# A change to a kernel

A Trainium2 kernel in raw Bass. Each change is traced through the code before it is run; then its result is given, and at the end why.

## The inputs

The reference program's inputs, by name, type and shape:

~~~text
x: float32 [64, 64, 256]
ctx_2048: float32 [64, 64, 256]
L0_xattn_Wg: float32 [32, 64]
L0_xattn_bg: float32 [32]
L0_xattn_Wtheta: float32 [32, 64]
L0_xattn_btheta: float32 [32]
L0_xattn_Wphi: float32 [32, 64]
L0_xattn_bphi: float32 [32]
L0_xattn_Wz: float32 [64, 32]
L0_xattn_bz: float32 [64]
L0_xattn_gamma: float32 [64]
L0_xattn_beta: float32 [64]
L1_xattn_ln1_w: float32 [256]
L1_xattn_ln1_b: float32 [256]
L1_xattn_ln2_w: float32 [256]
L1_xattn_ln2_b: float32 [256]
L1_xattn_maa_x: float32 [256]
L1_xattn_maa_w1: float32 [256, 160]
L1_xattn_maa_w2: float32 [5, 32, 256]
L1_xattn_maa_stack: float32 [5, 256]
L1_xattn_time_decay: float32 [256]
L1_xattn_decay_w1: float32 [256, 64]
L1_xattn_decay_w2: float32 [64, 256]
L1_xattn_faaaa: float32 [32, 8]
L1_xattn_Wr: float32 [256, 256]
L1_xattn_Wk: float32 [256, 256]
L1_xattn_Wv: float32 [256, 256]
L1_xattn_Wg: float32 [256, 256]
L1_xattn_Wo: float32 [256, 256]
L1_xattn_gn_w: float32 [256]
L1_xattn_gn_b: float32 [256]
L1_xattn_ffn_maa_k: float32 [256]
L1_xattn_ffn_maa_r: float32 [256]
L1_xattn_ffn_Wk: float32 [256, 256]
L1_xattn_ffn_Wr: float32 [256, 256]
L1_xattn_ffn_Wv: float32 [256, 256]
~~~

## The kernel

This version passes the check below. Parts that the changes do not touch are left out, as marked.

~~~python
from contextlib import ExitStack
import concourse.bass as bass
from concourse import mybir
F32 = mybir.dt.float32
ALU = mybir.AluOpType
ACT = mybir.ActivationFunctionType
AX = mybir.AxisListType
P = 128
WARM_0, WARM_1, WARM_A, WARM_B, WARM_C, WARM_D = 8, 2, 2, 2, 6, 17
B, C, T, CI = 64, 64, 256, 32
L, E, H, S = C, T, 32, 8
EPS = 1e-5
PAIRS = B // 2
QUADS = B // 4
NB = 8
CHUNKS = B // NB
TOK = NB * L
TILES = TOK // P
EC = E // P
L1 = L + 1
# ... lines 21 to 24 left out
WR, WK, WV, WG, WO, FK, FR, FV = range(8)
C_PROD, C_SELF, C_ONES, C_AVG, C_HALF, C_ID = 0, 8, 9, 10, 11, 12
ONES, AVG, HALF, ID = 0, 1, 2, 3
def wait(eng, sem, value):
    if isinstance(value, int) and value <= 0:
        return
    eng.wait_ge(sem, value)
def wait_apart(nc, dve, sem, value, spare):
    dve.wait_ge(sem, value)
    if not isinstance(value, int):
        nc.vector.memset(spare, 0.0)
def keep_warm(nc, lhs, rhs, bank, count):
    for _ in range(count):
        nc.tensor.matmul(bank[:, 0:T], lhs, rhs, start=True, stop=True)
def attention(nc, sem, t, d):
# ... lines 40 to 54 left out
    def inside(pi):
        return not isinstance(pi, int) or 0 <= pi < PAIRS
    ctx = ExitStack()
    with ctx:
# ... lines 59 to 82 left out
        def _(sp):
# ... lines 84 to 87 left out
            for dst, src in ((wg, d["Wg"]), (wzT, d["WzT"]), (bg, d["bg"]), (bz, d["bz"]), (bth, d["bth"]),
                             (bph[2 * CI:4 * CI, :], d["bph"])):
                sp.dma_start(dst[:, :], src).then_inc(s_w, 16)
# ... lines 91 to 103 left out
        def _(pool):
# ... lines 105 to 107 left out
            for dst, src in ((t["cst"][:, ONES:ID, :], d["cst"][:, C_ONES:C_ID, :]), (t["vec"], d["vec"]), (t["bnv"], d["bnv"]), (t["wsq"][:, 0:WO], d["wsq"][:, 0:WO]), (t["wsq"][:, FK:], d["wsq"][:, FK:]), (t["w1"], d["w1"]),
                             (t["w2"], d["w2"][0:P, :]), (t["dw1"], d["dw1"]), (t["s0"], d["s0"]),
                             (t["prev1"], d["prev1"]), (t["prev0"], d["prev0"])):
                pool.dma_start(dst[(slice(None),) * len(dst.shape)], src).then_inc(t["s_late"], 16)
            pool.dma_start(t["low_w"][0:MIX, :], d["w2"][P:P + MIX, :]).then_inc(t["s_late"], 16)
            pool.dma_start(t["low_w"][DEC:2 * DEC, :], d["dw2"]).then_inc(t["s_late"], 16)
            for e in range(S):
                rows = slice(HH * e, HH * e + HH)
                pool.dma_start(t["wsq"][rows, WO, :, :], d["wsq"][e:P:S, WO, :, :]).then_inc(t["s_late"], 16)
                pool.dma_start(t["gn_eh"][rows, :, :], d["vec"][e:P:S, GNW:GNB + 1, :]).then_inc(t["s_late"], 16)
            pool.wait_ge(t["s_late"], 16 * LATE)
            pool.wait_ge(s_cst, 16)
            first = t["cst"][:, ONES, 0:P:S]
            wv = t["wsq"][:, WV, :, :].rearrange("p c (g e) -> p (c g) e", e=S)
            wg = t["wsq"][:, WG, :, :].rearrange("p c (o h e) -> p (c o) h e", o=EC, e=S)
            s0 = t["s0"]
            idn = ident.rearrange("p (e h) -> p e h", e=S)
            nc.gpsimd.memset(t["pick"][:, :, :], 0.0).then_inc(s_pick, 1)
            nc.gpsimd.tensor_copy(t["turn_eh"][:, :, :], ident.rearrange("p (h e) -> p e h", e=S)).then_inc(s_pick, 1)
# ... lines 127 to 129 left out
            nc.gpsimd.tensor_copy(wg_eh[:, :, :].rearrange("p a (e h) -> p a h e", e=S), wg).then_inc(s_pick, 1)
# ... lines 131 to 134 left out
            for w_, at in ((2, 9), (1, 12)):
# ... lines 136 to 138 left out
                pool.wait_ge(s_pick, at + 3)
            nc.gpsimd.tensor_scalar(sum_v[:, :, 0], sum_v[:, :, 0], 1.0 / S, 1.0, ALU.mult, ALU.mult).then_inc(s_pick, 1)
            nc.gpsimd.tensor_scalar(sum_s[:, :, 0, :], sum_s[:, :, 0, :], 1.0 / S, 1.0, ALU.mult, ALU.mult).then_inc(s_pick, 1)
            nc.gpsimd.tensor_scalar(t["avg_eh"][:, :, :], sum_i[:, 0:1, :].broadcast_to([P, S, HH]), 1.0 / S, 1.0, ALU.mult, ALU.mult).then_inc(s_pick, 1)
            pool.wait_ge(s_pick, 18)
            nc.gpsimd.tensor_tensor(wv, wv, sum_v[:, :, 0:1].broadcast_to([P, EC * H, S]), ALU.subtract).then_inc(s_pick, 1)
            nc.gpsimd.tensor_tensor(s0[:, :, :, :], s0[:, :, :, :], sum_s[:, :, 0:1, :].broadcast_to([P, 2, S, B]), ALU.subtract).then_inc(s_pick, 1)
# ... lines 146 to 271 left out
        def _(dve):
# ... lines 273 to 276 left out
            def scale(pi, p, e):
# ... lines 278 to 281 left out
                for i in range(2):
                    nc.vector.tensor_scalar(pr[b][:, i, :], pr[b][:, i, :], ri[b][:, i:i + 1], None, ALU.mult).then_inc(s_scl, 1)
# ... lines 284 to 312 left out
            nc.vector.tensor_scalar(bgb[:, :], ones[:, :], bg[:, 0:1], None, ALU.mult).then_inc(s_bgb, 1)
# ... lines 314 to 322 left out
def norm_params(nc, sem, t):
# ... lines 324 to 326 left out
    with ctx:
# ... lines 328 to 352 left out
        def _(dve):
# ... lines 354 to 359 left out
            nc.vector.tensor_tensor(mv[:, 5:6], mv[:, 3:4], mv[:, 3:4], ALU.mult).then_inc(s_dev, 1)
# ... lines 361 to 366 left out
            nc.vector.tensor_tensor(t["bna"][:, :], mv[:, 6:7], t["bnv"][:, 0:1], ALU.mult).then_inc(s_par, 1)
            dve.wait_ge(s_par, 1)
            nc.vector.tensor_tensor(mv[:, 7:8], mv[:, 2:3], t["bna"][:, :], ALU.mult).then_inc(s_par, 1)
# ... lines 370 to 372 left out
def rwkv(nc, sem, t, d, out):
    wyz, cst, vec, wsq, low_w, xr_in = t["wyz"], t["cst"], t["vec"], t["wsq"], t["low_w"], t["x_chunk"]
    ident, ones_head, pick, gn_eh = cst[:, ID, :], cst[:, ONES, :], t["pick"], t["gn_eh"]
    turn_eh, avg_head = (t[x][:, :, :].rearrange("p e h -> p (e h)") for x in ("turn_eh", "avg_eh"))
    def col(v, c):
        return vec[:, v, c:c + 1]
    x_in, x_biased, z_ready = t["x_in"], sem("x_biased"), sem("z_ready")
    st1, mv1_s, ln1_var, ln1_rstd, zn_ready = sem("ln1_stats"), sem("ln1_moments"), sem("ln1_var"), sem("ln1_rstd"), sem("zn_ready")
    xn_ready, xprev, sx_ready, xm_ready = sem("xn_ready"), sem("xprev_ready"), sem("sx_ready"), sem("xm_ready")
    mix_tanh, mod_ready, x5_ready = sem("mix_tanh"), sem("modulated"), sem("x5_ready")
    dec_tanh, dec_done, dec_exp, w_ready = sem("decay_tanh"), sem("decay_done"), sem("decay_exp"), sem("w_ready")
    v_ready, k_ready, r_ready, gate_ready = sem("v_ready"), sem("k_ready"), sem("r_ready"), sem("gate_ready")
    a_done = sem("a_matmuls_done")
    v_spread = [sem("v_spread_0"), sem("v_spread_1")]
    ruk_ready, head_sum, bonus_ready = sem("ruk_ready"), sem("head_sum_done"), sem("bonus_ready")
    kv_ready, col_ready, scanned, prod_ready, prod_used, att_done = sem("kv_ready"), sem("col_ready"), sem("scanned"), sem("prod_ready"), sem("prod_used"), sem("att_done")
    att_copied, att_sq, var_ln, gn_rstd, gn_scaled, ag_ready = sem("att_copied"), sem("att_squared"), sem("var_ln"), sem("gn_rstd"), sem("att_scaled"), sem("att_gated")
    x1_ready, st2, mv2_s, ln2_var, ln2_rstd, zn2_ready = sem("x1_ready"), sem("ln2_stats"), sem("ln2_moments"), sem("ln2_var"), sem("ln2_rstd"), sem("zn2_ready")
    xn2_ready, xprev2, sx2_ready, xk_ready, xr_ready = sem("xn2_ready"), sem("xprev2_ready"), sem("sx2_ready"), sem("xk_ready"), sem("xr_ready")
# ... lines 392 to 399 stand in the diff
              "dec1": (dec_tanh, 1, 1), "h0": (bonus_ready, 1, 2), "h1": (bonus_ready, 2, 2),
              "v0": (v_ready, 1, 2), "v1": (v_ready, 2, 2), "k0": (k_ready, 1, 2), "k1": (k_ready, 2, 2),
              "r0": (r_ready, 1, 2), "r1": (r_ready, 2, 2), "g0": (gate_ready, 1, 2), "g1": (gate_ready, 2, 2)}
    for j in range(5):
        A_READ[f"w{j}a"], A_READ[f"w{j}b"] = (mod_ready, 2 * j + 1, 10), (mod_ready, 2 * j + 2, 10)
    NA, NA_COUNT = len(A_ORDER), len(A_COUNT)
    C_ORDER = ["var0", "var1", "o0", "o1", "T0", "T1", "k0", "k1", "r0", "r1", "v0", "v1"]
    C_READ = {"var0": (var_ln, 1, 2), "var1": (var_ln, 2, 2), "o0": (x1_ready, 1, 2), "o1": (x1_ready, 2, 2),
              "T0": (xn2_ready, 1, 2), "T1": (xn2_ready, 2, 2), "k0": (relu_ready, 1, 2), "k1": (relu_ready, 2, 2),
              "r0": (rr_ready, 1, 2), "r1": (rr_ready, 2, 2), "v0": (y_mid, 1, 2), "v1": (y_mid, 2, 2)}
    NC = len(C_ORDER)
    MIX_OF = [1, 2, 0, 3, 4]
    X5_READ_BY = ["dec1", "v1", "k1", "r1", "g1"]
    ctx = ExitStack()
    with ctx:
# ... lines 415 to 425 left out
        sx = sb("sx", [P, EC * NB, L])
        sx2 = sb("sx2", [P, EC * NB, L])
# ... lines 428 to 430 left out
        x5 = [sb(f"x5_{i}", [P, EC * NB, L]) for i in range(2)]
# ... lines 432 to 435 left out
        vb = [sb(f"vb_{h}", [P, S, TOK]) for h in range(2)]
        st = [sb(f"state_{q}", [P, 4, NB, L]) for q in range(2)]
        attc = sb("attc", [P, 2, TOK])
        bon = [sb(f"bonus_{h}", [P, TOK]) for h in range(2)]
# ... lines 440 to 443 left out
        kk = sb("kk", [P, EC, TOK])
        abank = [pb(f"ps_a{i}") for i in range(3)]
        cbank = [pb(f"ps_c{i}") for i in range(2)]
        w = [pb(f"ps_w{h}") for h in range(2)]
        att = pb("ps_att")
        block = ctx.enter_context(nc.Block())
        def bt(ap):
            return ap.rearrange("p (b t) -> p b t", t=L)
        def ab(name):
            return abank[A_ORDER.index(name) % 3]
        def wide(ap):
            return bt(ap).rearrange("p b (a t) -> p a b t", a=1).broadcast_to([P, 4, NB, L])
        def cb(name):
            return cbank[C_ORDER.index(name) % 2]
# ... lines 458 to 463 stand in the diff
        @block.sync
        def _(sp):
            def load_x(n):
                wait(sp, z_ready, n)
                sp.dma_start(xr_in[:, :, :], d["x"][bass.ds(n * TILES, TILES)].rearrange("a p f -> p a f")).then_inc(x_in, 16)
            def spread_v(n, h):
                sp.wait_ge(v_ready, n * 2 + h + 1)
                wait(sp, prod_used, n * 4 + 2 * h - 2)
                for i in range(S):
                    sp.dma_start(vb[h][i:P:S, :, :], v[h][:, :]).then_inc(v_spread[h], 16)
            def store(n):
                sp.wait_ge(out_ready, n * 2 + 2)
                sp.dma_start(out[bass.ds(n * TILES, TILES)].rearrange("a p f -> p a f"), y).then_inc(stored, 16)
            def body(n, c=True, a=True, x=True):
# ... lines 478 to 496 left out
        def _(pool):
            def rstd(n, var_sem, sem_out, src, dst):
                pool.wait_ge(var_sem, n * 2 + 2)
                nc.gpsimd.tensor_tensor(dst[:, 0, :], src[:, 0, :], t["mhalf"][:, :], ALU.pow).then_inc(sem_out, 1)
                pool.wait_ge(sem_out, n * 2 + 1)
                nc.gpsimd.tensor_tensor(dst[:, 1, :], src[:, 1, :], dst[:, 0, :], ALU.mult).then_inc(sem_out, 1)
            def prev(n, shift_sem, sem_out, src, dst):
                wait(pool, shift_sem, n)
                for c in range(EC):
                    nc.gpsimd.tensor_copy(dst[:, NB * c:NB * c + NB, 0], src[:, c, bass.ds(n * NB, NB)]).then_inc(sem_out, 1)
            def b_kv(n, p, h, q):
                if q == 0:
                    pool.wait_ge(v_spread[h], n * 16 * S + 16 * S)
                    pool.wait_ge(k_ready, n * 2 + h + 1)
                src = vb[h][:, q:S:2, :].rearrange("p e (b t) -> p e b t", t=L)
                wait(pool, prod_ready, n * 4 + 2 * h + q - 1)
                nc.gpsimd.tensor_tensor(st[q][:, :, :, 1:L], src[:, :, :, 0:L - 1], wide(k[p][h][:, :])[:, :, :, 0:L - 1],
                                        ALU.mult).then_inc(kv_ready, 1)
            def add_x(n, j):
                pool.wait_ge(mod_ready, n * 10 + 2 * j + 2)
                nc.gpsimd.tensor_tensor(x5[j % 2][:, :, :], x5[j % 2][:, :, :], xn[:, :, 1:L1], ALU.add).then_inc(x5_ready, 1)
            def body(n, p, a=True, b=True, c=True, z=True):
                q = 1 - p
                if a:
                    prev(n + 1, sx_ready, xprev, t["prev1"], xn)
                if c:
                    prev(n - 1, sx2_ready, xprev2, t["prev0"], xn2)
                if b:
                    b_kv(n, p, 0, 1)
                if a:
                    add_x(n + 1, 0)
                if b:
                    b_kv(n, p, 1, 0)
                if a:
                    add_x(n + 1, 1)
                if c:
# ... lines 533 to 540 stand in the diff
                    rstd(n + 2, ln1_var, ln1_rstd, ve1, rs1)
                if a:
                    b_kv(n + 1, q, 0, 0)
                    add_x(n + 1, 4)
            rstd(0, ln1_var, ln1_rstd, ve1, rs1)
            prev(0, sx_ready, xprev, t["prev1"], xn)
            rstd(1, ln1_var, ln1_rstd, ve1, rs1)
            for j in range(5):
                add_x(0, j)
            b_kv(0, 0, 0, 0)
            body(0, 0, c=False)
            with pool.Fori(1, CHUNKS - 4, 2) as n:
                body(n, 1)
                body(n + 1, 0)
            body(CHUNKS - 3, 1)
            body(CHUNKS - 2, 0, z=False)
            body(CHUNKS - 1, 1, a=False, z=False)
            body(CHUNKS, 0, a=False, b=False, z=False)
        @block.tensor
        def _(pe):
            def warm(count):
                keep_warm(nc, ident, cst[:, 0:2, :].rearrange("p a b -> p (a b)"), att, count)
            def a_bank(n, name):
# ... lines 564 to 573 stand in the diff
                g = C_ORDER.index(name)
                s, i, count = C_READ[C_ORDER[g - 2]]
                if s is y_mid:
                    pe.wait_ge(s, n * count + i)
                else:
                    pe.wait_ge(s, n * count + i)
                return cbank[g % 2]
            def turn(src, bank_of, n, c):
                bank = bank_of(n, f"T{c}")
                for m in range(TILES):
                    mm = nc.tensor.transpose(bank[:, P * m:P * m + P], src[:, E * m + P * c:E * m + P * c + P], ident)
                return mm
            def project(bank, weight, src, o):
                for c in range(EC):
                    mm = nc.tensor.matmul(bank[:, :], wsq[:, weight, c, P * o:P * o + P], src(c), start=(c == 0), stop=(c == EC - 1))
                return mm
            def a_turn(n):
                pe.wait_ge(zn_ready, n * TILES + TILES)
                for c in range(EC):
                    turn(zn, a_bank, n, c).then_inc(a_done, 1)
            def a_mix(n):
                pe.wait_ge(xm_ready, n * 2 + 2)
                for name, lo, hi in (("m0", 0, P), ("m1", P, P + MIX)):
                    bank = a_bank(n, name)
                    for c in range(EC):
                        mm = nc.tensor.matmul(bank[0:hi - lo, :], t["w1"][:, c, lo:hi], xm[:, TOK * c:TOK * c + TOK],
                                              start=(c == 0), stop=(c == EC - 1))
                    mm.then_inc(a_done, 1)
            def a_mod(n, j):
                i = MIX_OF[j]
                pe.wait_ge(mix_tanh, n * 2 + (2 if i == 4 else 1))
                for c, name in enumerate((f"w{j}a", f"w{j}b")):
                    bank = a_bank(n, name)
                    if i < 4:
                        lhs, rhs = t["w2"][MIX * i:MIX * i + MIX, P * c:P * c + P], t1[MIX * i:MIX * i + MIX, :]
                    else:
                        lhs, rhs = low_w[0:MIX, P * c:P * c + P], low_t[0:MIX, :]
                    nc.tensor.matmul(bank[:, :], lhs, rhs, start=True, stop=True).then_inc(a_done, 1)
            def x5_half(j):
                return lambda c: x5[j % 2][:, NB * c:NB * c + NB, :].rearrange("p b t -> p (b t)")
            def a_dec1(n):
                pe.wait_ge(x5_ready, n * 5 + 1)
                bank = a_bank(n, "dec1")
                for c in range(EC):
                    mm = nc.tensor.matmul(bank[DEC:2 * DEC, :], t["dw1"][:, c, :], x5_half(0)(c), start=(c == 0), stop=(c == EC - 1))
                mm.then_inc(a_done, 1)
            def a_dec2(n, h):
                pe.wait_ge(dec_tanh, n + 1)
                wait(pe, scanned, (n - 1) * 16 + 8 * h + 8)
                nc.tensor.matmul(bt(w[h][:, :])[:, :, 1:L], low_w[DEC:2 * DEC, P * h:P * h + P],
                                 bt(low_t[DEC:2 * DEC, :])[:, :, 0:L - 1], start=True, stop=True).then_inc(dec_done, 1)
            def a_proj(n, j, letter, weight):
                pe.wait_ge(x5_ready, n * 5 + j + 1)
                for o in range(EC):
# ... lines 628 to 640 stand in the diff
                    wait(pe, att_copied, n * 2 + h)
                for i in range(4):
                    mm = nc.tensor.matmul(att[32 * i:32 * i + 32, :], pick[:, q, :], vb[h][:, 2 * i + q, :],
                                          start=(q == 0), stop=False)
                mm.then_inc(prod_used, 1)
            def b_bonus(n, h):
                pe.wait_ge(bonus_ready, n * 2 + h + 1)
                nc.tensor.matmul(att[:, :], turn_eh, bon[h][:, :], start=False, stop=True).then_inc(att_done, 1)
            def c_var(n):
                for h in range(2):
                    pe.wait_ge(att_sq, n * 2 + h + 1)
                    nc.tensor.matmul(c_bank(n, f"var{h}")[:, :], avg_head, sq[h][:, :], start=True, stop=True).then_inc(c_done, 1)
            def rows(n, name, lhs, weight):
                i = int(name[1])
                bank = c_bank(n, name)
                for m in range(2):
                    for c in range(EC):
                        lo = P * (2 * i + m)
                        mm = nc.tensor.matmul(bank[:, E * m:E * m + E], lhs(c)[:, lo:lo + P], wsq[:, weight, c, :],
                                              start=(c == 0), stop=(c == EC - 1))
                mm.then_inc(c_done, 1)
            def c_out(n):
                pe.wait_ge(ag_ready, n * 2 + 2)
                for i in range(2):
                    bank = c_bank(n, f"o{i}")
                    for m in range(2):
                        lo = P * (2 * i + m)
                        z = wyz[:, bass.ds(n * TILES + 2 * i + m, 1), :].rearrange("p a f -> p (a f)")
                        nc.tensor.matmul(bank[:, E * m:E * m + E], ident, z, start=True, stop=False)
                        for c in range(EC):
                            mm = nc.tensor.matmul(bank[:, E * m:E * m + E], ag[:, c, lo:lo + P], wsq[:, WO, c, :],
                                                  start=False, stop=(c == EC - 1))
                    mm.then_inc(c_done, 1)
            def c_turn(n):
                pe.wait_ge(zn2_ready, n * TILES + TILES)
                for c in range(EC):
                    turn(zn2, c_bank, n, c).then_inc(c_done, 1)
            def c_key(n):
                pe.wait_ge(xk_ready, n * 2 + 2)
                for o in range(EC):
                    project(c_bank(n, f"k{o}"), FK, lambda c: zn2[:, TOK * c:TOK * c + TOK], o).then_inc(c_done, 1)
            def c_recept(n):
                pe.wait_ge(xr_ready, n * 2 + 2)
                rows(n, "r0", lambda c: xrr[:, c, :], FR)
                rows(n, "r1", lambda c: xrr[:, c, :], FR)
            def c_value(n):
                pe.wait_ge(kk_ready, n * 2 + 2)
# ... lines 688 to 709 stand in the diff
                    b_reduce(n, 0, 0)
                if a:
                    a_mod(n + 1, 2)
                    a_dec1(n + 1)
# ... lines 714 to 738 stand in the diff
                if a:
                    a_dec2(n + 1, 1)
            warm(WARM_D)
            a_turn(0)
            warm(9)
            a_mix(0)
            a_mod(0, 0)
            warm(2)
            a_mod(0, 1)
            warm(1)
            a_mod(0, 2)
            a_dec1(0)
            warm(2)
            a_dec2(0, 0)
            a_dec2(0, 1)
# ... lines 754 to 768 stand in the diff
            b_reduce(0, 0, 1)
            b_bonus(0, 0)
            a_dec2(1, 0)
# ... lines 772 to 780 stand in the diff
            with pe.Fori(1, CHUNKS - 2, 2) as n:
                body(n)
                body(n + 1)
            c_var(CHUNKS - 2)
            a_proj(CHUNKS - 1, 4, "g", WG)
            b_head_sum(CHUNKS - 1, 0)
            c_out(CHUNKS - 2)
            b_reduce(CHUNKS - 1, 0, 0)
            b_head_sum(CHUNKS - 1, 1)
            b_reduce(CHUNKS - 1, 0, 1)
            b_bonus(CHUNKS - 1, 0)
            c_turn(CHUNKS - 2)
            b_reduce(CHUNKS - 1, 1, 0)
            c_key(CHUNKS - 2)
            c_recept(CHUNKS - 2)
            c_value(CHUNKS - 2)
            b_reduce(CHUNKS - 1, 1, 1)
            b_bonus(CHUNKS - 1, 1)
# ... lines 799 to 803 left out
            c_turn(CHUNKS - 1)
# ... lines 805 to 809 left out
        def _(act):
# ... lines 811 to 813 left out
            def state_column(n, h, q):
                part = 2 * h + q
                wait(act, prod_ready, n * 4 + part - 1)
                nc.scalar.activation(st[q][:, :, :, 0], t["s0"][:, h, q:S:2, bass.ds(n * NB, NB)], ACT.Copy).then_inc(col_ready, 1)
            def normalise(n, s_rstd, rsb, dst, s_out):
                act.wait_ge(s_rstd, n * 2 + 2)
                if not isinstance(n, int):
# ... lines 821 to 828 left out
            def a_xn(n):
                wait(act, x5_ready, n * 5)
                for c in range(EC):
                    act.wait_ge(a_done, a_at(n, f"T{c}"))
                    nc.scalar.activation(xn[:, NB * c:NB * c + NB, 1:L1], bt(ab(f"T{c}")[:, :]), ACT.Identity,
                                         bias=col(LN1B, c), scale=col(LN1W, c)).then_inc(xn_ready, 1)
            def a_tanh(n):
                act.wait_ge(a_done, a_at(n, "m0"))
                nc.scalar.activation(t1[:, :], ab("m0")[:, :], ACT.Tanh).then_inc(mix_tanh, 1)
                act.wait_ge(a_done, a_at(n, "m1"))
                nc.scalar.activation(low_t[0:MIX, :], ab("m1")[0:MIX, :], ACT.Tanh).then_inc(mix_tanh, 1)
            def a_dec(n):
                act.wait_ge(a_done, a_at(n, "dec1"))
                wait(act, dec_done, n * 2)
                nc.scalar.activation(low_t[DEC:2 * DEC, :], ab("dec1")[DEC:2 * DEC, :], ACT.Tanh).then_inc(dec_tanh, 1)
            def a_w(n, h):
                wh = bt(w[h][:, :])[:, :, 1:L]
# ... lines 846 to 849 left out
            def a_copy(n, letter, dst, sem_out):
                for h in range(2):
                    act.wait_ge(a_done, a_at(n, f"{letter}{h}"))
                    if letter == "v":
                        wait(act, bonus_ready, (n - 1) * 2 + h + 1)
                        wait(act, v_spread[h], n * 16 * S)
                    nc.scalar.activation(dst[h][:, :], ab(f"{letter}{h}")[:, :], ACT.Copy).then_inc(sem_out, 1)
            def a_gate(n, p):
                for h in range(2):
                    act.wait_ge(a_done, a_at(n, f"g{h}"))
                    nc.scalar.activation(gate[p][h][:, :], ab(f"g{h}")[:, :], ACT.Silu).then_inc(gate_ready, 1)
# ... lines 861 to 880 left out
            def c_xn2(n):
                for c in range(EC):
                    act.wait_ge(c_done, c_at(n, f"T{c}"))
                    nc.scalar.activation(xn2[:, NB * c:NB * c + NB, 1:L1], bt(cb(f"T{c}")[:, :]), ACT.Identity,
                                         bias=col(LN2B, c), scale=col(LN2W, c)).then_inc(xn2_ready, 1)
            def c_kk(n):
                for c in range(EC):
                    act.wait_ge(c_done, c_at(n, f"k{c}"))
                    nc.scalar.activation(kk[:, c, :], cb(f"k{c}")[:, :], ACT.Relu).then_inc(relu_ready, 1)
                for c in range(EC):
                    act.wait_ge(relu_ready, n * 2 + c + 1)
                    nc.scalar.activation(kk[:, c, :], kk[:, c, :], ACT.Square).then_inc(kk_ready, 1)
            def c_rr(n):
                for i in range(2):
                    act.wait_ge(c_done, c_at(n, f"r{i}"))
                    nc.scalar.activation(rr[:, 2 * i:2 * i + 2, :], cb(f"r{i}")[:, :].rearrange("p (m f) -> p m f", m=2),
# ... lines 897 to 906 stand in the diff
                    state_column(n, 0, 1)
                    if a:
                        a_w(n, 1)
                if a:
                    a_tanh(n + 1)
                if z:
                    a_bias(n + 2)
                if c:
                    c_x1(n - 1)
                if a:
                    a_dec(n + 1)
                if b:
                    state_column(n, 1, 0)
                if c:
# ... lines 921 to 932 stand in the diff
                    state_column(n, 1, 1)
                if c:
                    c_rr(n - 1)
                if z:
                    a_norm(n + 2)
                if a:
                    a_copy(n + 1, "k", k[q], k_ready)
                    state_column(n + 1, 0, 0)
                    a_copy(n + 1, "r", r[q], r_ready)
                if b:
                    b_att(n, 1)
                    c_square(n, 1)
            act.wait_ge(init_done, 3)
            a_bias(0)
            state_column(0, 0, 0)
            state_column(0, 0, 1)
            a_norm(0)
            a_xn(0)
            a_bias(1)
            a_tanh(0)
            a_dec(0)
            a_w(0, 0)
            a_w(0, 1)
            a_copy(0, "v", v, v_ready)
# ... lines 957 to 964 stand in the diff
            a_dec(1)
            b_att(0, 0)
            a_w(1, 0)
            a_copy(1, "v", v, v_ready)
            c_square(0, 0)
            state_column(0, 1, 1)
            a_norm(2)
            a_copy(1, "k", k[1], k_ready)
            state_column(1, 0, 0)
            a_copy(1, "r", r[1], r_ready)
            b_att(0, 1)
            c_square(0, 1)
            with act.Fori(1, CHUNKS - 4, 2) as n:
                body(n, 1)
# ... lines 979 to 989 left out
            c_xn2(CHUNKS - 2)
# ... lines 991 to 998 left out
        def _(dve):
            def moments(n, src_sem, src_at, stb, mvb, veb, s_st, s_mv, s_var):
# ... lines 1001 to 1008 left out
                nc.vector.tensor_scalar(veb[:, 1, :], mvb[:, :, 0], -1.0, None, ALU.mult).then_inc(s_var, 1)
            def a_z(n):
                dve.wait_ge(x_biased, n + 1)
                z = wyz[:, bass.ds(n * TILES, TILES), :]
                nc.vector.scalar_tensor_tensor(z, z, t["bna"][:, 0:1], xr_in[:, :, :], ALU.mult, ALU.add).then_inc(z_ready, 1)
                moments(n, z_ready, n + 1, st1b, mv1, ve1, st1, mv1_s, ln1_var)
            def a_shift(n):
                dve.wait_ge(xn_ready, n * 2 + 2)
                dve.wait_ge(xprev, n * 2 + 2)
                nc.vector.tensor_tensor(sx[:, :, :], xn[:, :, 0:L], xn[:, :, 1:L1], ALU.subtract).then_inc(sx_ready, 1)
                dve.wait_ge(sx_ready, n + 1)
                for c in range(EC):
                    nc.vector.scalar_tensor_tensor(bt(xm[:, TOK * c:TOK * c + TOK]), sx[:, NB * c:NB * c + NB, :], col(MAAX, c),
                                                   xn[:, NB * c:NB * c + NB, 1:L1], ALU.mult, ALU.add).then_inc(xm_ready, 1)
            def a_mod(n, j):
                wait(dve, a_done, a_at(n, X5_READ_BY[j - 2]) if j >= 2 else a_at(n - 1, X5_READ_BY[4 - j]))
                for c, name in enumerate((f"w{j}a", f"w{j}b")):
                    dve.wait_ge(a_done, a_at(n, name))
                    nc.vector.scalar_tensor_tensor(x5[j % 2][:, NB * c:NB * c + NB, :], bt(ab(name)[:, :]), col(STK0 + MIX_OF[j], c),
                                                   sx[:, NB * c:NB * c + NB, :], ALU.add, ALU.mult).then_inc(mod_ready, 1)
            def b_ruk(n, p):
                for h in range(2):
                    dve.wait_ge(k_ready, n * 2 + h + 1)
                    dve.wait_ge(r_ready, n * 2 + h + 1)
                    wait(dve, att_done, n * 2 + h - 1)
                    nc.vector.scalar_tensor_tensor(bon[h][:, :], r[p][h][:, :], col(BONUS, h), k[p][h][:, :], ALU.mult, ALU.mult).then_inc(ruk_ready, 1)
            def b_bonus(n, h):
# ... lines 1036 to 1041 stand in the diff
                if q == 0:
                    dve.wait_ge(w_ready, n * 2 + h + 1)
                dve.wait_ge(kv_ready, n * 4 + part + 1)
                dve.wait_ge(col_ready, n * 4 + part + 1)
                for i in range(4):
                    row = st[q][:, i, :, :].rearrange("p b t -> p (b t)")
                    nc.vector.tensor_tensor_scan(row, w[h][:, :], row, 0.0,
                                                 ALU.mult, ALU.add).then_inc(scanned, 1)
                if q == 0:
                    dve.wait_ge(r_ready, n * 2 + h + 1)
                dve.wait_ge(scanned, n * 16 + 4 * part + 4)
                nc.vector.tensor_tensor(src, st[q][:, :, :, :], wide(r[p][h][:, :]), ALU.mult).then_inc(prod_ready, 1)
            def c_gn(n, p):
                for h in range(2):
                    dve.wait_ge(gn_rstd, n * 2 + h + 1)
                    nc.vector.scalar_tensor_tensor(ag[:, h, :], attc[:, h, :], gn_eh[:, 0, h:h + 1], sq[h][:, :], ALU.mult, ALU.mult).then_inc(gn_scaled, 1)
                for h in range(2):
                    dve.wait_ge(gn_scaled, n * 2 + h + 1)
                    dve.wait_ge(gate_ready, n * 2 + h + 1)
                    nc.vector.scalar_tensor_tensor(ag[:, h, :], ag[:, h, :], gn_eh[:, 1, h:h + 1], gate[p][h][:, :], ALU.add, ALU.mult).then_inc(ag_ready, 1)
            def c_x1(n):
                moments(n, x1_ready, n * 2 + 2, st2b, mv2, ve2, st2, mv2_s, ln2_var)
            def c_shift(n):
# ... lines 1065 to 1067 left out
                nc.vector.tensor_tensor(sx2[:, :, :], xn2[:, :, 0:L], xn2[:, :, 1:L1], ALU.subtract).then_inc(sx2_ready, 1)
                dve.wait_ge(sx2_ready, n + 1)
                for dst, v_, s_out in ((lambda c: zn2[:, TOK * c:TOK * c + TOK], FMK, xk_ready), (lambda c: xrr[:, c, :], FMR, xr_ready)):
                    for c in range(EC):
                        nc.vector.scalar_tensor_tensor(bt(dst(c)), sx2[:, NB * c:NB * c + NB, :], col(v_, c),
                                                       xn2[:, NB * c:NB * c + NB, 1:L1], ALU.mult, ALU.add).then_inc(s_out, 1)
            def c_final(n):
                for i in range(2):
                    dve.wait_ge(rr_ready, n * 2 + i + 1)
                    dve.wait_ge(c_done, c_at(n, f"v{i}"))
                    if i == 0:
                        dve.wait_ge(xr_ready, n * 2 + 2)
                    nc.vector.scalar_tensor_tensor(y[:, 2 * i:2 * i + 2, :], rr[:, 2 * i:2 * i + 2, :], 1.0,
                                                   cb(f"v{i}")[:, :].rearrange("p (m f) -> p m f", m=2), ALU.add, ALU.mult).then_inc(y_mid, 1)
                for i in range(2):
                    dve.wait_ge(y_mid, n * 2 + i + 3)
                    nc.vector.scalar_tensor_tensor(y[:, 2 * i:2 * i + 2, :], y[:, 2 * i:2 * i + 2, :], 0.5,
                                                   wyz[:, bass.ds(n * TILES + 2 * i, 2), :], ALU.mult, ALU.add).then_inc(out_ready, 1)
            def body(n, p, a=True, b=True, c=True, z=True):
# ... lines 1087 to 1100 stand in the diff
                    b_scan(n, p, 0, 1)
                if a:
# ... lines 1103 to 1121 stand in the diff
                if a:
                    a_mod(n + 1, 4)
            nc.vector.memset(eps[:, 0:1], EPS).then_inc(init_done, 1)
            for h in range(2):
                nc.vector.memset(bt(w[h][:, :])[:, :, 0], 0.0).then_inc(init_done, 1)
            dve.sem_inc(y_mid, 2)
            dve.sem_inc(stored, 16)
            dve.wait_ge(init_done, 3)
            a_z(0)
            a_shift(0)
            a_z(1)
            for j in range(5):
                a_mod(0, j)
            body(0, 0, c=False)
            with dve.Fori(1, CHUNKS - 4, 2) as n:
                body(n, 1)
                body(n + 1, 0)
            body(CHUNKS - 3, 1)
            body(CHUNKS - 2, 0, z=False)
            b_scan(CHUNKS - 1, 1, 0, 0)
            b_ruk(CHUNKS - 1, 1)
            b_scan(CHUNKS - 1, 1, 0, 1)
            c_gn(CHUNKS - 2, 0)
            b_bonus(CHUNKS - 1, 0)
            b_scan(CHUNKS - 1, 1, 1, 0)
# ... lines 1147 to 1152 stand in the diff
def program(nc, d, out):
    ctx = ExitStack()
    with ctx:
        def sb(name, shape):
            return ctx.enter_context(nc.sbuf_tensor(name, shape, F32))
        def sem(name):
            return ctx.enter_context(nc.semaphore(name))
        t = {
            "wyz": sb("wyz", [P, PAIRS, T]),
            "stats": sb("stats", [P, PAIRS, 6]),
            "cst": sb("cst", [P, 4, P]),
            "vec": sb("vec", [P, 16, EC]),
            "bnv": sb("bnv", [P, 2]),
            "wsq": sb("wsq", [P, 8, EC, E]),
# ... lines 1167 to 1170 left out
            "s0": sb("s0", [P, 2, S, B]),
# ... lines 1172 to 1178 left out
            "turn_eh": sb("turn_eh", [P, S, HH]),
            "avg_eh": sb("avg_eh", [P, S, HH]),
# ... lines 1181 to 1187 left out
def _constants():
    import numpy as np
    i = np.arange(P)
    same_head = (i[:, None] // S == i[None, :] // S).astype(np.float32)
    out = np.zeros((13, P, P), np.float32)
    for e in range(S):
        out[C_PROD + e] = same_head * ((i[None, :] % S == e).astype(np.float32) - 1.0 / S)
    out[C_SELF] = np.eye(P, dtype=np.float32) - same_head / S
    out[C_ONES] = same_head
    out[C_AVG] = same_head / S
# ... lines 1198 to 1200 left out
def kernel(**inputs):
# ... lines 1202 to 1213 left out
    arrays = {
# ... lines 1215 to 1228 left out
        "s0": ctx[:, 2:2 + S, :].reshape(B, 2, P, S).transpose(2, 1, 3, 0),
# ... lines 1230 to 1242 left out
~~~

## The check

Each version is built for the chip and then run in the instruction-level simulator with its race detector on. The run must end, and the outputs must be finite and agree with the reference within bounds. A version can fail by a data race, a semaphore race, a deadlock, NaN or inf, wrong values, a read of memory that it has not written, or a refusal by the build. The simulator fills memory that was never written with NaN and refuses most reads of bytes that still belong to an earlier tile.

## Change 1, to the kernel above

~~~diff
--- before.py
+++ after.py
@@ -392,8 +392,8 @@
     relu_ready, kk_ready, rr_ready, y_mid, out_ready, stored = sem("relu_ready"), sem("kk_ready"), sem("rr_ready"), sem("y_mid"), sem("out_ready"), sem("out_stored")
     c_done = sem("c_matmuls_done")
     init_done = sem("init_done")
-    A_ORDER = ["g0", "g1", "T0", "T1", "m0", "m1", "h0", "w0a", "w0b", "h1", "w1a", "w1b", "w2a", "w2b", "dec1",
-               "v0", "v1", "w3a", "w3b", "k0", "k1", "w4a", "w4b", "r0", "r1"]
+    A_ORDER = ["T0", "T1", "g0", "g1", "h0", "h1", "m0", "m1", "w0a", "w0b", "w1a", "w1b", "w2a", "w2b", "dec1",
+               "v0", "v1", "w3a", "w3b", "k0", "k1", "r0", "r1", "w4a", "w4b"]
     OWN = ("g0", "g1", "h0", "h1")
     A_COUNT = [x for x in A_ORDER if x not in ("h0", "h1")]
     A_READ = {"T0": (xn_ready, 1, 2), "T1": (xn_ready, 2, 2), "m0": (mix_tanh, 1, 2), "m1": (mix_tanh, 2, 2),
@@ -458,6 +458,10 @@
         def a_body(n, name):
             return n if name in OWN else n - 1
         def a_at(n, name):
+            if isinstance(n, int) and n == 0 and name in ("T0", "T1"):
+                return A_COUNT.index(name) + 1
+            if isinstance(n, int) and n == CHUNKS - 1 and name in OWN:
+                return (n + 1) * NA_COUNT - 2 + A_COUNT.index(name) - 1
             return (a_body(n, name) + 1) * NA_COUNT - 2 + A_COUNT.index(name) + 1
         def c_at(n, name):
             return n * NC + C_ORDER.index(name) + 1
@@ -533,8 +537,6 @@
                     rstd(n - 1, ln2_var, ln2_rstd, ve2, rs2)
                 if a:
                     add_x(n + 1, 2)
-                if b:
-                    b_kv(n, p, 1, 1)
                 if a:
                     add_x(n + 1, 3)
                 if z:
@@ -564,10 +566,11 @@
                 g = A_ORDER.index(name)
                 first = isinstance(n, int) and n == 0 and name not in OWN
                 same = [i for i in range(NA) if i % 3 == g % 3 and not (first and A_ORDER[i] in OWN)]
-                at = same.index(g)
-                before = A_ORDER[same[at - 1]]
+                last = isinstance(n, int) and n == CHUNKS - 1 and name in OWN
+                here = [i for i in same if i < g and not (last and A_ORDER[i] not in OWN)]
+                before = A_ORDER[here[-1] if here else same[-1]]
                 s, i, count = A_READ[before]
-                in_body = a_body(n, name) if at else a_body(n, name) - 1
+                in_body = a_body(n, name) if here else a_body(n, name) - 1
                 wait(pe, s, (in_body if before in OWN else in_body + 1) * count + i)
                 return abank[g % 3]
             def c_bank(n, name):
@@ -628,13 +631,7 @@
                     project(a_bank(n, f"{letter}{o}"), weight, x5_half(j), o).then_inc(a_done, 1)
             def b_head_sum(n, h):
                 pe.wait_ge(ruk_ready, n * 2 + h + 1)
-                if isinstance(n, int) and n == CHUNKS - 1:
-                    pe.wait_ge(gate_ready, n * 2 + 2)
-                    wait(pe, bonus_ready, n * 2 + h)
-                    bank = ab(f"h{h}")
-                else:
-                    bank = a_bank(n, f"h{h}")
-                nc.tensor.matmul(bank[:, :], ones_head, bon[h][:, :], start=True, stop=True).then_inc(head_sum, 1)
+                nc.tensor.matmul(a_bank(n, f"h{h}")[:, :], ones_head, bon[h][:, :], start=True, stop=True).then_inc(head_sum, 1)
             def b_reduce(n, h, q):
                 pe.wait_ge(prod_ready, n * 4 + 2 * h + q + 1)
                 if q == 0:
@@ -688,22 +685,20 @@
                 rows(n, "v0", lambda c: kk[:, c, :], FV)
                 rows(n, "v1", lambda c: kk[:, c, :], FV)
             def body(n, a=True, b=True, c=True):
+                if a:
+                    a_turn(n + 1)
                 if b:
                     a_proj(n, 4, "g", WG)
-                if a:
-                    a_turn(n + 1)
                 if c:
                     c_var(n - 1)
+                if b:
+                    b_head_sum(n, 0)
+                    b_head_sum(n, 1)
                 if a:
                     a_mix(n + 1)
-                if b:
-                    b_head_sum(n, 0)
-                if a:
                     a_mod(n + 1, 0)
                 if c:
                     c_out(n - 1)
-                if b:
-                    b_head_sum(n, 1)
                 if a:
                     a_mod(n + 1, 1)
                 if b:
@@ -714,25 +709,24 @@
                 if b:
                     b_reduce(n, 0, 1)
                     b_bonus(n, 0)
-                if c:
-                    c_turn(n - 1)
                 if a:
                     a_dec2(n + 1, 0)
                     a_proj(n + 1, 1, "v", WV)
                 if c:
+                    c_turn(n - 1)
+                if a:
+                    a_mod(n + 1, 3)
+                if c:
                     c_key(n - 1)
-                if a:
-                    a_mod(n + 1, 3)
-                if c:
                     c_recept(n - 1)
                     c_value(n - 1)
                 if a:
                     a_proj(n + 1, 2, "k", WK)
+                if b:
+                    b_reduce(n, 1, 0)
+                if a:
+                    a_proj(n + 1, 3, "r", WR)
                     a_mod(n + 1, 4)
-                if b:
-                    b_reduce(n, 1, 0)
-                if a:
-                    a_proj(n + 1, 3, "r", WR)
                 if b:
                     b_reduce(n, 1, 1)
                     b_bonus(n, 1)
@@ -754,15 +748,15 @@
             a_proj(0, 1, "v", WV)
             a_mod(0, 3)
             a_proj(0, 2, "k", WK)
+            a_proj(0, 3, "r", WR)
             a_mod(0, 4)
-            a_proj(0, 3, "r", WR)
+            a_turn(1)
             a_proj(0, 4, "g", WG)
-            a_turn(1)
+            b_head_sum(0, 0)
+            b_head_sum(0, 1)
             b_reduce(0, 0, 0)
             a_mix(1)
-            b_head_sum(0, 0)
             a_mod(1, 0)
-            b_head_sum(0, 1)
             a_mod(1, 1)
             a_mod(1, 2)
             a_dec1(1)
@@ -772,9 +766,9 @@
             a_proj(1, 1, "v", WV)
             a_mod(1, 3)
             a_proj(1, 2, "k", WK)
+            b_reduce(0, 1, 0)
+            a_proj(1, 3, "r", WR)
             a_mod(1, 4)
-            a_proj(1, 3, "r", WR)
-            b_reduce(0, 1, 0)
             b_reduce(0, 1, 1)
             b_bonus(0, 1)
             a_dec2(1, 1)
@@ -897,10 +891,10 @@
                                          ACT.Tanh, scale=0.5).then_inc(rr_ready, 1)
             def body(n, p, a=True, b=True, c=True, z=True):
                 q = 1 - p
+                if a:
+                    a_xn(n + 1)
                 if b:
                     a_gate(n, p)
-                if a:
-                    a_xn(n + 1)
                 if c:
                     c_rstd(n - 1)
                 if b:
@@ -921,12 +915,11 @@
                     c_norm(n - 1)
                 if b:
                     b_att(n, 0)
-                if c:
-                    c_xn2(n - 1)
                 if a:
                     a_w(n + 1, 0)
                     a_copy(n + 1, "v", v, v_ready)
                 if c:
+                    c_xn2(n - 1)
                     c_kk(n - 1)
                 if b:
                     c_square(n, 0)
@@ -957,8 +950,8 @@
             a_norm(1)
             a_copy(0, "k", k[0], k_ready)
             a_copy(0, "r", r[0], r_ready)
+            a_xn(1)
             a_gate(0, 0)
-            a_xn(1)
             a_tanh(1)
             a_bias(2)
             state_column(0, 1, 0)
@@ -1036,6 +1029,14 @@
                 dve.wait_ge(head_sum, n * 2 + h + 1)
                 dve.wait_ge(v_ready, n * 2 + h + 1)
                 nc.vector.tensor_tensor(bon[h][:, :], ab(f"h{h}")[:, :], v[h][:, :], ALU.mult).then_inc(bonus_ready, 1)
+            def b_kv(n, p, h, q):
+                if q == 0:
+                    dve.wait_ge(v_spread[h], n * 16 * S + 16 * S)
+                    dve.wait_ge(k_ready, n * 2 + h + 1)
+                src = vb[h][:, q:S:2, :].rearrange("p e (b t) -> p e b t", t=L)
+                wait(dve, prod_ready, n * 4 + 2 * h + q - 1)
+                nc.vector.tensor_tensor(st[q][:, :, :, 1:L], src[:, :, :, 0:L - 1], wide(k[p][h][:, :])[:, :, :, 0:L - 1],
+                                        ALU.mult).then_inc(kv_ready, 1)
             def b_scan(n, p, h, q):
                 part = 2 * h + q
                 src = vb[h][:, q:S:2, :].rearrange("p e (b t) -> p e b t", t=L)
@@ -1087,14 +1088,15 @@
                 q = 1 - p
                 if b:
                     b_scan(n, p, 0, 0)
+                if b:
+                    b_ruk(n, p)
                 if a:
                     a_shift(n + 1)
                 if b:
-                    b_ruk(n, p)
+                    b_bonus(n, 0)
+                    b_bonus(n, 1)
                 if c:
                     c_gn(n - 1, q)
-                if b:
-                    b_bonus(n, 0)
                 if a:
                     a_mod(n + 1, 0)
                 if b:
@@ -1103,19 +1105,18 @@
                     a_mod(n + 1, 1)
                 if c:
                     c_x1(n - 1)
-                if b:
-                    b_bonus(n, 1)
                 if a:
                     a_mod(n + 1, 2)
+                if b:
+                    b_scan(n, p, 1, 0)
                 if c:
                     c_shift(n - 1)
-                if b:
-                    b_scan(n, p, 1, 0)
                 if a:
                     a_mod(n + 1, 3)
                 if z:
                     a_z(n + 2)
                 if b:
+                    b_kv(n, p, 1, 1)
                     b_scan(n, p, 1, 1)
                 if c:
                     c_final(n - 1)
@@ -1147,6 +1148,7 @@
             c_x1(CHUNKS - 2)
             b_bonus(CHUNKS - 1, 1)
             c_shift(CHUNKS - 2)
+            b_kv(CHUNKS - 1, 1, 1, 1)
             b_scan(CHUNKS - 1, 1, 1, 1)
             c_final(CHUNKS - 2)
             body(CHUNKS, CHUNKS % 2, a=False, b=False, z=False)
~~~

### Trace

1. The hunks in order.
   - `A_ORDER` is permuted: T first, then g, h0 and h1 adjacent, r before w4. This changes the `abank[... % 3]` mapping and `A_COUNT`.
   - `a_at` gains two special cases (chunk 0 T, last chunk OWN).
   - Pool's `body` loses `b_kv(n, p, 1, 1)`.
   - `a_bank` gets a new predecessor rule for the last chunk.
   - `b_head_sum` always uses `a_bank`.
   - PE `body` and prologue are reordered (T, g, h, c_turn, w3, r, w4).
   - ACT `body` and prologue move `a_xn` before `a_gate`, and `c_xn2` after the v copy.
   - DVE gains `b_kv`, which writes `st[q]`, reads `vb[h]` and `k`, and increments `kv_ready`.
   - DVE `body` is reordered, and `b_kv(…,1,1)` is added in the body and in the tail.

2. `a_at`. `A_COUNT` has 23 names: T0, T1, g0, g1, m0, … w4b. Chunk 0 issues T0, T1, then 19 others, with no g before body 0. T0 gives 1 by the special case. m0 has index 4: 0·23−2+5 = 3, which is its true place. w4b has index 22: 21. Body 0 begins with T0 of chunk 1: 23−2+1 = 22. Then g0 of chunk 0: 23−2+3 = 24. Chunk 7 has no T before its g: 8·23−2+2−1 = 183, and the first increment after 7·23+21 = 182 is 183. The counts close.

3. Bank predecessors. Indices: T0 0, T1 1, g0 2, g1 3, h0 4, h1 5, m0 6, m1 7, w0a 8, …, dec1 14, v0 15, v1 16, w3a 17, w3b 18, k0 19, k1 20, r0 21, r1 22, w4a 23, w4b 24.
   - T0 of chunk n has an empty `here`, so `before` is w4b; the wait is `mod_ready` (n−1)·10+10, and at n=0 it is 0 and skipped.
   - g0 takes w4a of the same chunk: n·10+9.
   - g1 takes T0 of chunk n+1: `xn_ready` 2(n+1)+1.
   - h0 takes T1; h1 takes g0; m0 takes g1; m1 takes h0; w0a takes h1.
   - For chunk 0, m0 drops OWN names and takes T0.
   - For chunk 7, g1 takes w4b, h0 takes r1, and h1 takes g0.
   Each is the last printed user of that bank. PE body order T, g, h, m, w0, w1, w2, dec1, v, w3, k, r, w4 agrees with `A_ORDER`, and so does the prologue.

4. x5 reuse with r before w4. `a_mod(n, 4)` writes `x5[0]` after `a_at(n, "k1")`, the reader of j=2. r reads `x5[1]`, filled at j=3, and waits `x5_ready` 5n+4. For j=1 of the next chunk, `X5_READ_BY[3]` is r1. Closed by those waits.

5. Is there a cycle from h0 and h1 coming before m? PE waits `ruk_ready`; DVE issues `b_ruk(n)` right after scan part 0 and before `a_shift`. The h0 bank needs `xn_ready`, from ACT's `a_xn(n+1)`, now first in ACT's body. DVE's `b_bonus` waits `head_sum` and comes before `c_gn`, while `c_out` comes after h1 on PE. No cycle there.

6. Is there a cycle from the c_turn move? ACT's `c_xn2(n-1)` follows the v copy. v needs `x5_ready` for j=1 and bank v0's predecessor w2a, read by DVE's `a_mod(n+1, 2)`, which precedes `c_shift`. PE issues v, then c_turn, then w3, whose bank waits are dec1 and v0, both read by ACT before `c_xn2` or along with it. DVE's `b_scan(n,1,0)` precedes `c_shift` and needs `kv_ready` 4n+3 from Pool and `col_ready` 4n+3 from ACT's earlier `state_column(n,1,0)`. PE's `b_reduce(n,1,0)` sits after k and needs only `prod_ready` 4n+3. No cycle appears in the printed lines.

7. DVE's new `b_kv(n,p,1,1)`: who orders its operands? With q=1 it skips the `v_spread` and `k_ready` waits. DVE has already waited `kv_ready` 4n+3 in `b_scan(n,1,0)`, and Pool's part 2 had waited `v_spread[1]` and `k_ready`; `b_ruk` also waits `k_ready`. `st[1]` is free by `prod_ready` 4n+2. Operands are SBUF at partition 0, an ordinary Vector `tensor_tensor`. Legal and covered.

8. `kv_ready` now has two incrementers. Per chunk, Pool posts parts 0, 1, 2 and DVE posts part 3; `b_scan` waits `n * 4 + part + 1`. Is the fourth increment always DVE's? Pool's next one is `b_kv(n + 1, q, 0, 0)`, late in its body. Its waits are `v_spread[0]` for chunk n+1, `k_ready` 2(n+1)+1, and `prod_ready` 4(n+1)−1 = 4n+3. Take n=0: `prod_ready` ≥ 3 is met after `b_scan(0,0,1,0)`. DVE then still has `a_mod(1,3)`, `a_z(2)`, and only after those `b_kv(0,0,1,1)`.

9. Does something else hold Pool behind DVE's `b_kv`? Before its own, Pool does `add_x(n+1,3)`, waiting `mod_ready` from `a_mod(n+1,3)`, and `rstd(n+2)`, waiting `ln1_var` from `a_z(n+2)`. Both come before DVE's `b_kv`, not after it. `k_ready` for chunk n+1 comes from ACT's copy of k; PE issues that k before `b_reduce(n,1,0)`, and ACT's preceding `state_column(n,1,1)` waits only `prod_ready` 4n+2. `spread_v(n+1,0)` waits `prod_used` 4n+2. None needs part 3. So the two increments are unordered.

10. The consequence at n=0. Three increments have been posted. DVE issues `b_kv` and then `b_scan(0,0,1,1)`, which waits `kv_ready` ≥ 4. Pool's chunk 1 part 0 can supply that fourth increment while DVE's own write of `st[1]` is unfinished; the scan then reads `st[1]`. The Trainium skill says that a same-engine read-after-write on VectorE needs a semaphore and that the drain is not a visibility fence, so program order does not rescue it. The wait's value 4 can be met by either engine's increment. In the old code all four came from Pool in one sequence, each complete before the count could reach the next value as far as one queue gives it.

11. The same holds for the middle trips: at n=3, the wait for 16 can be met by Pool's chunk 4 part 0. At n=7 there is no later Pool `b_kv`, so the tail's `kv_ready` ≥ 32 is unambiguous. The next scan, at 4n+5, needs both increments, so only part 3's wait is affected.

12. Remaining places: C-bank order is unchanged by the PE moves (var, o, T, k, r, v), and `att` still runs reduce 00, 01, bonus, 10, 11, bonus. `a_gate` after `a_xn` matches the new `a_done` order. Nothing more is found.

13. Weighing: the counts, banks and moves close; the fault is `kv_ready` shared by Pool and DVE with no order between chunk n part 3 and chunk n+1 part 0. It is present in the first body whatever the actual timing. A data race on `st[1]` is its consequence, but the ambiguous wait is the primary fault. The forecast is a semaphore race on `kv_ready`.

Verdict before the run: it fails with a semaphore race (chance of passing: 5 in 100).

### Result

The version failed with a semaphore race.

~~~text
SemaphoreRace: Pool (I-1340) increments semaphore 164:kv_ready from 4 to 5 and is not ordered after DVE (I-3700)'s wait for it >= 4, which can be met by DVE (I-3698) (incremented it to 4) and also by this update: on hardware the wait may pass after either.
~~~

## Trying a fix

Steps 8 to 10 name it: DVE I-3698 is part 3's `b_kv`, I-3700 its scan's wait for 4, and Pool I-1340 chunk 1 part 0, raising `kv_ready` to 5. A semaphore for DVE alone separates the counts without delaying Pool; Pool's count becomes three per chunk.

~~~diff
--- before.py
+++ after.py
@@ -387,4 +387,5 @@
     ruk_ready, head_sum, bonus_ready = sem("ruk_ready"), sem("head_sum_done"), sem("bonus_ready")
     kv_ready, col_ready, scanned, prod_ready, prod_used, att_done = sem("kv_ready"), sem("col_ready"), sem("scanned"), sem("prod_ready"), sem("prod_used"), sem("att_done")
+    kv_last = sem("kv_last")
     att_copied, att_sq, var_ln, gn_rstd, gn_scaled, ag_ready = sem("att_copied"), sem("att_squared"), sem("var_ln"), sem("gn_rstd"), sem("att_scaled"), sem("att_gated")
     x1_ready, st2, mv2_s, ln2_var, ln2_rstd, zn2_ready = sem("x1_ready"), sem("ln2_stats"), sem("ln2_moments"), sem("ln2_var"), sem("ln2_rstd"), sem("zn2_ready")
@@ -1037,5 +1038,5 @@
                 wait(dve, prod_ready, n * 4 + 2 * h + q - 1)
                 nc.vector.tensor_tensor(st[q][:, :, :, 1:L], src[:, :, :, 0:L - 1], wide(k[p][h][:, :])[:, :, :, 0:L - 1],
-                                        ALU.mult).then_inc(kv_ready, 1)
+                                        ALU.mult).then_inc(kv_last, 1)
             def b_scan(n, p, h, q):
                 part = 2 * h + q
@@ -1043,5 +1044,8 @@
                 if q == 0:
                     dve.wait_ge(w_ready, n * 2 + h + 1)
-                dve.wait_ge(kv_ready, n * 4 + part + 1)
+                if part == 3:
+                    dve.wait_ge(kv_last, n + 1)
+                else:
+                    dve.wait_ge(kv_ready, n * 3 + part + 1)
                 dve.wait_ge(col_ready, n * 4 + part + 1)
                 for i in range(4):
~~~

Each semaphore now has one incrementing engine. Pool posts parts 0 to 2, so scans wait for 3n+1 to 3n+3; DVE posts part 3 once per chunk, so its scan waits for n+1 on its own write. Pool's next write of `st[1]` still waits for `prod_ready` 4n+4. One more semaphore should fit among the 256 on the core, of which some are reserved. The remaining risk is a fault in the reordered bodies that the early stop hid; it looks small, since banks and counts close. Chance of passing: 86 in 100.

The patched version passed the check.

The pass bears out the diagnosis, and the patch cures the fault: `kv_last` counts only DVE's part 3, so Pool's next increment can no longer stand in for it. Pool gains no wait, and part 3 stays on DVE as the change set out. The printed lines show no other `b_kv` count to mend. The run did not test the counts one by one, and the patched version was not run on a chip.

## Why change 1 failed

The rule is the simulator's, for a wait for at least a count: an increment that the wait did not count, and that could stand in for one that it did, must be ordered after the wait, or after all the increments that it counted. Before the change Pool alone posted `kv_ready`, so its next increment followed the counted ones in its own order. With the fourth increment on DVE, Pool's next followed only three of them.

Harm on a chip is unclear. The Trainium skill's page on VectorE denies that the drain makes a same-engine read-after-write safe, but the stale bytes it measured are a `[P,1]` statistic used as a scalar operand and, for a streamed tile, the writer's tail, and one intervening op removes them. Here the tail lies in row 3, scanned after three other scans.

The trace in hindsight. The forecast of a semaphore race was right. Steps 8 and 9 decided it: the count of 4 at n=0, and no printed wait placing Pool's chunk 1 part 0 behind DVE's part 3.

One clause is false: step 6 says that `b_reduce(n, 1, 0)` needs only `prod_ready` 4n+3, but with q=0 it also waits for `att_copied` at `n * 2 + h` = 2n+1. The forecast does not rest on that clause.

Step 9 rested partly on left-out lines: the sync engine's `body`, which likely sets where `spread_v` stands in its queue, and most of `moments`. The message settles that doubt for the first body. The failing run stopped there, so it says nothing of step 11's middle trips.

Step 10's unfinished write and step 13's data race on `st[1]` are shown neither by the message nor by the measured cases. The patched version changes only the `kv` counting and keeps the reordered bodies and bank rules, so its pass agrees with the count and bank checks of steps 2 and 3.

To carry over. When one of several producers on a counting semaphore moves to another engine, check for each wait value whether an increment that it does not count, from either engine, can arrive before one that it counts; look for an order that places it after the consumer's wait or after the counted increments, or give the moved producer a semaphore of its own.
